# A change to a kernel

A Trainium2 kernel in raw Bass. Each change is traced through the code before it is run; then its result is given, and at the end why.

## The inputs

From the reference program:

~~~python
kernel_name = 'mk_gnn_ffn_d1_gnn_r8_e2c68f'
~~~

The reference program's inputs, by name, type and shape:

~~~text
x: float32 [1250, 512]
src: int32 [21250]
dst: int32 [21250]
edge_attr_20: float32 [21250, 20]
edge_attr_3: float32 [21250, 3]
edge_weight: float32 [21250]
L0_gnn_W_in2f_s: float32 [128, 128]
L0_gnn_W_in2f_v: float32 [128, 128]
L0_gnn_Wf1: float32 [20, 128]
L0_gnn_bf1: float32 [128]
L0_gnn_Wf2: float32 [128, 768]
L0_gnn_bf2: float32 [768]
L0_gnn_W1_s: float32 [256, 128]
L0_gnn_W1_v: float32 [256, 128]
L0_gnn_W2_s: float32 [128, 128]
L0_gnn_W2_v: float32 [128, 128]
L0_ffn_w_gating: float32 [512, 16]
L0_ffn_w1: float32 [16, 512, 256]
L0_ffn_w2: float32 [16, 256, 512]
~~~

## The kernel

This version passes the check below. Parts that the changes do not touch are left out, as marked.

~~~python
import concourse.bass as bass
from concourse import mybir
from contextlib import ExitStack
import numpy as np
F32 = mybir.dt.float32
BF16 = mybir.dt.bfloat16
I32 = mybir.dt.int32
U32 = mybir.dt.uint32
ALU = mybir.AluOpType
ACT = mybir.ActivationFunctionType
AX = mybir.AxisListType
N = 1250
E = 21250
D = 512
C = 128
NRBF = 20
P = 125
NC = N // P
SPLIT = 112
EC = E // P
HALF = 4
NB = 2 * NC
BIG, SMALL = (P + 1) // 2, P // 2
COLS = 64
LAG = 2
TILES = (E + NB * 127) // 128
# ... lines 27 to 33 left out
R_W, R_U, R_DST, R_SRC = 20, 21, 24, 25
KS = 5
KS_ACT = 5
FULL = NC
# ... lines 38 to 43 stand in the diff
TB = 128
XD = 6
EMOST = -(-CAP // TB)
ETILES = (2 * N + NE * (TB - 1)) // TB
ESLOT = 4 * HID + 2 * D
ESLOTS = 14
EBASE = 3584 - ESLOT
EWITHIN = "a place in the ring of experts' weights, worked out from a count of at most 15"
LN2 = float(np.log(2.0))
EPS = 1e-5
Y0 = float(1.0 / np.sqrt(4.0 * np.pi))
# ... lines 55 to 58 left out
def wait_if(eng, sem, value):
    if isinstance(value, int) and value <= 0:
        return
    eng.wait_ge(sem, value)
# ... lines 63 to 68 left out
def build(nc, x_in, src_in, dst_in, ea_in, ev_in, ew_in, win_s, win_v, wf1_in, bf1_in, wf2_in, bf2_in,
          w1s_in, w1v_in, w2s_in, w2v_in, wg_in, we1_in, we2_in, out):
    ctx = ExitStack()
    with ctx:
        def sb(name, shape, dt=F32):
            return ctx.enter_context(nc.sbuf_tensor(name, shape, dt))
        def sem(name):
            return ctx.enter_context(nc.semaphore(name))
# ... lines 77 to 92 left out
        node_tab = nc.dram_tensor("node_tab", [N, D], F32).ap()
        edge_tab = nc.dram_tensor("edge_tab", [E + 1, REC], F32).ap()
        y_tab = nc.dram_tensor("y_tab", [N, D], F32).ap()
        iota_f = sb("iota_f", [128, 256])
        EARLY = EC * (REC + 4 + 3) + KS * (128 + 2 * WIDE)
        ROWS = 3 * ESLOT + XD * D + 2 * D + 2 * D
# ... lines 99 to 102 left out
        front = carve(part_of_big(EBASE + ESLOT, 3 * ESLOT))
        region = part_of_big(EBASE + 6 * ESLOT, 5 * ESLOT)
        shared = part_of_big(EBASE + 11 * ESLOT, max(EARLY, ROWS))
        edge_w = front(P, [EC])
# ... lines 107 to 116 stand in the diff
        wf2 = sb("wf2", [C, 4, C])
        bf2_raw = sb("bf2_raw", [C, 4])
# ... lines 119 to 122 left out
        step_diff = sb("step_diff", [128, 128])
        bf2_split = sb("bf2_split", [128, 4, C], BF16)
# ... lines 125 to 132 stand in the diff
        rstd = sb("rstd", [P, NC])
# ... lines 134 to 140 stand in the diff
        ea = region[0:P, o:o + EC * NRBF].rearrange("p (k f) -> p k f", f=NRBF)
        o += EC * NRBF
        ind_flat = region[0:P, o:o + NB * EC]
        ind = ind_flat.rearrange("p (b k) -> p b k", b=NB)
        o += NB * EC
        incl_flat = region[0:P, o:o + NB * EC]
        incl = incl_flat.rearrange("p (b k) -> p b k", b=NB)
        assert o + NB * EC <= NB * 4 * C
        bin_reset = carve(work)(P, [NB, EC])
        ev = front(P, [EC, 3])
        ew = front(P, [EC])
# ... lines 152 to 158 left out
        cnt = sb("cnt", [P, 8, NB])
# ... lines 160 to 190 left out
        spT = sb("spT", [C, 2, P])
        vT = sb("vT", [C, 2, 3, P])
# ... lines 193 to 199 stand in the diff
        masks = late(P, [2, NC + 1, NE], BF16)
        elane_oh = late(P, [2, NC, 128])
# ... lines 202 to 204 left out
        kept = small(P, [2, NE])
        tiles_i = small(P, [2, NE], I32)
        tiles_f = small(P, [3, NE])
        place_i = small(P, [3, 2, NC], I32)
        place = small(P, [2, 2, NC])
        before = small(1, [2, ETILES])
        cp1 = sb("cp1", [P, NC])
# ... lines 212 to 227 left out
        ps = ctx.enter_context(nc.psum_tensor("ps", [128, 8, 512], F32))
# ... lines 229 to 235 left out
        s_win = sem("s_win")
        s_winf = sem("s_winf")
        s_pool_const = sem("s_pool_const")
        s_dve = sem("s_dve")
        s_stats = sem("s_stats")
        s_sqrt = sem("s_sqrt")
        s_norm = sem("s_norm")
# ... lines 243 to 247 left out
        s_tabsb = sem("s_tabsb")
        s_tabst = [sem(f"s_tabst{b}") for b in range(2)]
        s_wprep = sem("s_wprep")
# ... lines 251 to 257 left out
        s_cntmm = sem("s_cntmm")
# ... lines 259 to 264 left out
        s_slots = sem("s_slots")
# ... lines 266 to 298 left out
        s_aTv = sem("s_aTv")
        s_aTa = sem("s_aTa")
        s_sv = sem("s_sv")
        s_spa = sem("s_spa")
        s_spT = sem("s_spT")
        s_vT = sem("s_vT")
# ... lines 305 to 320 stand in the diff
        s_einv = sem("s_einv")
        s_eidx = sem("s_eidx")
        s_we = [sem(f"s_we{e}") for e in range(NE)]
# ... lines 324 to 351 left out
        def twos(eng, count, step):
            for c in range(2):
                step(c, c, 0)
            with eng.Fori(1, count // 2) as i:
                for b in range(2):
                    step(2 * i + b, b, i)
        def ahead(eng, count, step):
            for c in range(2):
                step(c, c, 0, lambda k: True)
            with eng.Fori(1, count // 2 - 1) as i:
                for b in range(2):
# ... lines 363 to 368 stand in the diff
        def in_two(eng, to, of, done):
            for rows in (slice(0, SPLIT), slice(SPLIT, P)):
                eng.dma_start(to[rows], of[rows]).then_inc(done, 16)
        @block.sync
        def _(sp):
# ... lines 374 to 378 left out
            sp.dma_start(wf2_raw, wf2_in[:, 0:4 * C]).then_inc(s_win, 16)
            sp.dma_start(bf2_raw[:].rearrange("c (h o) -> c h o", o=2),
                         bf2_in[0:4 * C].rearrange("(h c o) -> c h o", h=2, o=2)).then_inc(s_win, 16)
            sp.dma_start(w1_raw[:, 0, :, :], w1s_in.rearrange("(f t) c -> f t c", t=2)).then_inc(s_win, 16)
# ... lines 383 to 394 stand in the diff
            sp.wait_ge(s_recv, 1)
            for rows in (slice(0, SPLIT), slice(SPLIT, P)):
# ... lines 397 to 400 left out
            sp.dma_start(agg, zero[:].unsqueeze(1).broadcast_to([128, NB, 4 * C])).then_inc(s_agg0, 16)
# ... lines 402 to 406 left out
            def load_second(e):
                sp.dma_start(part_of_big(place_of(e) + 4 * HID, 2 * D).rearrange("p (a d) -> p a d", a=2),
                             we2_in[e:e + 1, :, :].rearrange("o (a p) d -> p (o a) d", p=128)).then_inc(s_we[e], 16)
            def load_expert(e):
                load_first(e)
# ... lines 412 to 417 stand in the diff
                sp.wait_ge(s_acc, HALF * PEEL + 24 * e)
                load_first(e)
# ... lines 420 to 423 left out
            for c in range(NC):
                sp.wait_ge(s_x1, c + 1)
                for rows in (slice(0, SPLIT), slice(SPLIT, P)):
# ... lines 427 to 430 left out
            def store_y(c, b, n):
                wait_apart(sp, s_yn, c + 1, s_sp_tick)
                sp.dma_start(y_tab[bass.ds(P * c, SPLIT), :], xn[0:SPLIT, b, :]).then_inc(s_yst[b], 16)
                sp.dma_start(y_tab[bass.ds(P * c + SPLIT, P - SPLIT), :], xn[SPLIT:P, b, :]).then_inc(s_yst[b], 16)
# ... lines 435 to 445 left out
        def _(pool):
            pc = [0]
            def link(ins):
                pc[0] += 1
                ins.then_inc(s_pool_step, 1)
                pool.wait_ge(s_pool_step, pc[0])
            g_ = nc.gpsimd
# ... lines 453 to 457 left out
            g_.memset(bin_reset, 1.0).then_inc(s_reset, 1)
            pool.wait_ge(s_reset, 1)
            g_.memset(bin_reset[:, :, 0:1], 0.0).then_inc(s_reset, 1)
# ... lines 461 to 464 left out
            g_.memset(ident[:], 0.0).then_inc(s_pool_const, 1)
            g_.memset(tri[:], 1.0).then_inc(s_pool_const, 1)
            g_.memset(ones[:], 1.0).then_inc(s_pool_const, 1)
            g_.memset(ones3[:], 1.0).then_inc(s_pool_const, 1)
# ... lines 469 to 473 left out
            g_.memset(wf1[:], 0.0).then_inc(s_zeros, 1)
            g_.memset(bf2_split[:], 0.0).then_inc(s_zeros, 1)
            g_.memset(zero[:], 0.0).then_inc(s_zero, 1)
# ... lines 477 to 479 left out
            g_.iota(landed[:], pattern=[[16, (ETILES - 1) // 2], [0, 2]], base=16, channel_multiplier=0).then_inc(s_pool_const, 1)
# ... lines 481 to 483 left out
            link(g_.affine_select(out=step_diff[:], in_=step_diff[:], compare_op=ALU.not_equal, fill=-0.5, base=1,
                                  pattern=[[-1, 128]], channel_multiplier=1))
            g_.affine_select(out=step_diff[:], in_=step_diff[:], compare_op=ALU.not_equal, fill=0.5, base=-127,
                             pattern=[[-128, 128]], channel_multiplier=1).then_inc(s_pool_const, 1)
            pool.wait_ge(s_pool_const, 12)
            link(g_.tensor_tensor(group[:], ident[0:12, 0:4], ident[0:12, 4:8], ALU.add))
            link(g_.tensor_tensor(group[:], group[:], ident[0:12, 8:12], ALU.add))
            pool.wait_ge(s_evin, 96)
            link(g_.tensor_tensor(sq, ev, ev, ALU.mult))
            link(g_.tensor_tensor(nrm[:, 1, :], sq[:, :, 0], sq[:, :, 1], ALU.add))
# ... lines 494 to 500 stand in the diff
                ins = g_.tensor_copy(bf2_parts[:, j, :], bf2_b[:, j, :])
                if j < 2:
# ... lines 503 to 508 stand in the diff
                    which = idx_all[:, HALF * q:HALF * q + HALF]
                else:
                    which = idx16[:, m4, :]
                for t in range(REST if is_last(q) else HALF):
                    nc.gpsimd.indirect_dma_start(
                        rec[:, m4, t, :], None, edge_tab,
                        bass.IndirectOffsetOnAxis(ap=which[:, t:t + 1], axis=0)).then_inc(s_recin[m4], 16)
# ... lines 516 to 528 left out
            for b in range(2):
                pool.wait_ge(s_tabst[b], 32 * (NC // 2))
# ... lines 531 to 542 left out
            def gather_tokens(p):
                wait_if(pool, s_xdT, p - XD + 1)
                nc.gpsimd.indirect_dma_start(
                    xd[:, p % XD, :], None, y_tab,
                    bass.IndirectOffsetOnAxis(ap=eidx[:, p:p + 1], axis=0)).then_inc(s_xdin[p % XD], 16)
# ... lines 548 to 567 left out
        def _(act):
            chain = [0]
            def link(ins):
# ... lines 571 to 591 stand in the diff
            def norm_x(c, b):
                wait_if(act, s_xnT, c - 1)
                nc.scalar.activation(xn[:, b, :], x[:, bass.ds(c, 1), :].rearrange("p o d -> p (o d)"), ACT.Identity,
                                     bias=shift[:, bass.ds(c, 1)], scale=rstd[:, bass.ds(c, 1)]).then_inc(s_xn, 1)
            def copy_xT(c, b):
                act.wait_ge(s_xnT, c + 1)
                wait_if(act, s_tabmm, c - 1)
                nc.scalar.copy(xT[:, b, :], ps[:, 6 + b, 0:4 * P]).then_inc(s_xT, 1)
# ... lines 600 to 606 stand in the diff
            norm_x(0, 0)
            norm_x(1, 1)
            copy_xT(0, 0)
            def project(c, b, n, more):
                if more(1):
                    copy_xT(c + 1, 1 - b)
                if more(2):
# ... lines 614 to 620 left out
            for part, of in enumerate((0, 2, 1, 3)):
                ins = nc.scalar.activation(bf2_split[0:12, part, :], ps[0:12, 2, 256:384], ACT.Copy,
                                           scale=group[:, of:of + 1])
            ins.then_inc(s_wprep, 1)
            act.wait_ge(s_lane, 1)
            def lane_step(j, b):
                act.wait_ge(s_invmm, FULL + j - 1)
                for k in range(KS):
                    ins = nc.scalar.activation(lane_oh[:, b, k, :], iota_f[0:P, 0:128], ACT.Sign,
                                               bias=lane_half[:, bass.ds(KS * (FULL + j) + k, 1)])
                ins.then_inc(s_laneoh, 1)
            with act.Fori(0, (STEPS - FULL) // 2) as i:
                for b in range(2):
# ... lines 634 to 639 stand in the diff
                act.wait_ge(s_recT, q + 1)
                wait_if(act, s_hmm, q)
                nc.scalar.copy(fT, ps[:, 6, 0:128]).then_inc(s_fT, 1)
            def softplus_exp(q):
                act.wait_ge(s_hmm, q + 1)
                wait_if(act, s_h, q)
                nc.scalar.activation(sp_t[:, 0, :], ps[:, 7, :], ACT.Abs, bias=bf1[:, 0:1]).then_inc(s_act, 1)
                nc.scalar.activation(sp_t[:, 2, :], ps[:, 7, :], ACT.Relu, bias=bf1[:, 0:1]).then_inc(s_hread, 1)
                act.wait_ge(s_act, 2 * q + 1)
                nc.scalar.activation(sp_t[:, 1, :], sp_t[:, 0, :], ACT.Exp, scale=-1.0).then_inc(s_act, 1)
            def softplus_ln(q):
                act.wait_ge(s_act, 2 * q + 2)
                nc.scalar.activation(sp_t[:, 0, :], sp_t[:, 1, :], ACT.Ln, bias=1.0).then_inc(s_sp, 1)
            def scaled(q, m4, t):
                act.wait_ge(s_sc, HALF * q + t + 1)
                for i in range(3):
                    ins = nc.scalar.activation(msg[:, t, 5 + i, :], msg[:, t, 8, :], ACT.Copy,
                                               scale=rec[:, m4, t, R_U + i:R_U + i + 1])
                ins.then_inc(s_msga, 1)
            def weigh(q, m4, t):
                if t == 0:
                    act.wait_ge(s_lanes, q + 1)
                wait_if(act, s_scat, HALF * (q - 2) + t + 1)
# ... lines 663 to 669 stand in the diff
            softplus_ln(0)
# ... lines 671 to 692 left out
            def copy_aT(c, b):
# ... lines 694 to 700 stand in the diff
                nc.scalar.activation(sT[:, 0, :], ps[:, 7, 0:P], ACT.Abs).then_inc(s_act, 1)
                nc.scalar.activation(sT[:, 2, :], ps[:, 7, 0:P], ACT.Relu).then_inc(s_sread, 1)
                act.wait_ge(s_act, chain[0] + 2 * c + 1)
                nc.scalar.activation(sT[:, 1, :], sT[:, 0, :], ACT.Exp, scale=-1.0).then_inc(s_act, 1)
                act.wait_ge(s_act, chain[0] + 2 * c + 2)
                nc.scalar.activation(sT[:, 0, :], sT[:, 1, :], ACT.Ln, bias=1.0).then_inc(s_spa, 1)
                if more(2):
                    copy_aT(c + 2, b)
            copy_aT(0, 0)
            copy_aT(1, 1)
# ... lines 711 to 738 stand in the diff
                nc.scalar.activation(hs[:, b, :], ps[:, 2 + b, 0:HID], ACT.Relu).then_inc(s_hs, 1)
            def scale(p, b):
                act.wait_ge(s_eo, p + 1)
                wait_if(act, s_added[b], 16 * (p // 2))
                nc.scalar.activation(yo[:, b, :], ps[:, 5 + b, :], ACT.Copy, scale=egate[:, p:p + 1]).then_inc(s_yo, 1)
            relu(0, 0)
            act.wait_ge(s_egate, 1)
            for p in range(ETILES):
                if p + 1 < ETILES:
                    relu(p + 1, (p + 1) % 2)
                scale(p, p % 2)
        @block.vector
        def _(dve):
            chain = [0]
            def link(ins):
                chain[0] += 1
                ins.then_inc(s_dve, 1)
                dve.wait_ge(s_dve, chain[0])
            v = nc.vector
            def norm_scales(which):
# ... lines 759 to 765 left out
                v.tensor_tensor(ln_t[:, 2, :], ln_t[:, 4, :], ln_t[:, 5, :], ALU.add).then_inc(s_stats, 1)
            def norm_finish(which):
                link(v.reciprocal(ln_t[:, 4, :], ln_t[:, 3, :]))
                link(v.tensor_tensor(ln_t[:, 5, :], ln_t[:, 2, :], ln_t[:, 4, :], ALU.mult))
                link(v.tensor_tensor(ln_t[:, 4, :], ln_t[:, 5, :], ln_t[:, 3, :], ALU.add))
                link(v.tensor_scalar(ln_t[:, 5, :], ln_t[:, 4, :], 0.5, None, ALU.mult))
                link(v.reciprocal(rstd[:], ln_t[:, 5, :]))
                v.scalar_tensor_tensor(shift[:], ln_t[:, 0, :], -0.5, rstd[:], ALU.mult, ALU.mult).then_inc(s_norm, 1)
# ... lines 774 to 783 left out
            v.tensor_copy(cnt[:, 0, :], incl[:, :, EC - 1]).then_inc(s_rowtot, 1)
            dve.wait_ge(s_xin, 32)
            with dve.Fori(0, NC) as c:
                v.bn_stats(stats[:, bass.ds(c, 1), :].rearrange("p o s -> p (o s)"),
                           x[:, bass.ds(c, 1), :].rearrange("p o d -> p (o d)")).then_inc(s_dve, 1)
# ... lines 789 to 792 left out
            dve.wait_ge(s_cntmm, 1)
# ... lines 794 to 800 stand in the diff
            v.engine_nop().then_inc(s_tiles, 1)
            dve.wait_ge(s_sqrt, 2)
            norm_finish(0)
            for c in range(NB):
                v.scalar_tensor_tensor(incl[:, c, :], incl[:, c, :], cnt[:, 5, c:c + 1], ind[:, c, :],
                                       ALU.add, ALU.mult).then_inc(s_slotv, 1)
            dve.wait_ge(s_cum_b, 1)
            link(v.tensor_scalar(cum_b[:], ps[0:NB, 0, 64:65], float(LAG), None, ALU.add))
            v.tensor_scalar(cum_le[:], iota_f[0:NB, 0:SLOTCOLS], cum_b[:, 0:1], None, ALU.is_ge).then_inc(s_cum_le, 1)
            link(v.scalar_tensor_tensor(slot_i[:, 0, :], bucketf, -float(P), srcf, ALU.mult, ALU.add))
# ... lines 811 to 831 left out
            dve.wait_ge(s_sqrt, 1)
# ... lines 833 to 842 left out
            dve.wait_ge(s_slots, 1)
# ... lines 844 to 898 left out
            def lanes_of(q, m4, n4):
# ... lines 900 to 903 left out
                v.tensor_tensor(to, iota_f[:, 0:COLS].unsqueeze(1).broadcast_to([128, count, COLS]),
                                rec[:, m4, 0:count, R_SRC:R_SRC + 1].broadcast_to([128, count, COLS]),
                                ALU.is_equal).then_inc(s_lanes, 1)
# ... lines 907 to 924 left out
            def copy_aT(c, b):
# ... lines 926 to 932 stand in the diff
                v.tensor_copy(vT[:, b, :, :], ps[:, 4 + c % 3, P:4 * P].rearrange("p (i n) -> p i n", i=3)).then_inc(s_vT, 1)
                if more(2):
                    copy_aT(c + 2, b)
                dve.wait_ge(s_spa, c + 1)
# ... lines 937 to 945 stand in the diff
            copy_aT(1, 1)
            each(NC, chunk)
# ... lines 948 to 974 stand in the diff
            link(v.tensor_reduce(gs[:, 3, :], g[:, 0, :, :], AX.X, ALU.max))
            link(v.tensor_tensor(g[:, 2, :, :], g[:, 0, :, :], by_expert(gs[:, 3, :]), ALU.is_equal))
            first_of(1, g[:, 2, :, :])
            v.engine_nop().then_inc(s_masks, 1)
            link(v.tensor_reduce(gs[:, 0, :], g[:, 1, :, :], AX.X, ALU.add))
            link(v.reciprocal(gs[:, 2, :], gs[:, 0, :]))
            link(v.tensor_tensor(gs[:, 3, :], gs[:, 3, :], gs[:, 2, :], ALU.mult))
            link(v.tensor_tensor(gs[:, 6, :], gs[:, 2, :], gs[:, 3, :], ALU.add))
# ... lines 983 to 988 stand in the diff
            def by_choice(a):
                return a.broadcast_to([P, 2, NC, NE])
            link(v.tensor_scalar(kept[:, 1, :], cum[:, 0, NC, :], float(CAP), None, ALU.min))
            link(v.tensor_tensor(g[:, 4:6, :, :], cum[:, :, 0:NC, :], by_choice(kept.unsqueeze(2)), ALU.add))
            link(v.tensor_tensor(tiles_f[:, 0, :], cum[:, 1, NC, :], kept[:, 1, :], ALU.add))
# ... lines 994 to 1000 stand in the diff
                                 by_choice(tiles_f[:, 0, :].unsqueeze(1).unsqueeze(1)), ALU.add))
            link(v.tensor_tensor(g[:, 8:10, :, :], g[:, 8:10, :, :], g[:, 6:8, :, :], ALU.mult))
            link(v.tensor_reduce(gs[:, 8:10, :], g[:, 8:10, :, :], AX.X, ALU.add))
            link(v.scalar_tensor_tensor(gs[:, 9, :], gs[:, 3, :], 0.0, gs[:, 9, :], ALU.is_gt, ALU.mult))
            slot1, gate = gs[:, 8:10, :], gs[:, 2:4, :]
# ... lines 1006 to 1028 left out
            v.tensor_scalar(at_expert[:], before[:, 0, :], float(EBASE + ESLOT), None, ALU.add).then_inc(s_at, 1)
# ... lines 1030 to 1055 left out
        def _(pe):
            mm = nc.tensor.matmul
# ... lines 1058 to 1065 stand in the diff
                    ins = nc.tensor.transpose(ps[:, bank, P * m:P * m + P], part, ident[0:P, 0:P])
                ins.then_inc(signal, 1)
# ... lines 1068 to 1071 left out
            def invert(s, b, lanes_of_act=True):
# ... lines 1073 to 1076 left out
                for k in range(KS):
                    ins = mm(ps[:, bank, 0:2 * WIDE], lane_oh[:, b, k, :], tile_oh[:, b, k, :].bitcast(BF16),
# ... lines 1079 to 1081 left out
            def project(c, b, n, more):
                if more(1):
                    xn_T(c + 1, 1 - b)
# ... lines 1085 to 1092 stand in the diff
                    pe.wait_ge(s_slotv, c + 1)
                    ins = mm(ps[0:P, 2, 0:EC], ident[0:P, 0:P], incl[:, c, :], start=c == 0, stop=c == NB - 1)
                if last == NB:
                    ins.then_inc(s_slotsum, 1)
            pe.wait_ge(s_tiles, 1)
            mm(ps[0:NB, 0, 64:65], cnt[:, 2, :], ident[0:P, 0:1], start=True, stop=True).then_inc(s_cum_b, 1)
            slots_of(0, NB)
            pe.wait_ge(s_cum_le, 1)
            mm(ps[0:1, 0, 128:128 + SLOTCOLS], ones[0:NB, 0:1], cum_le[:], start=True, stop=True).then_inc(s_bucket, 1)
# ... lines 1102 to 1108 left out
            nc.tensor.transpose(ps[0:12, 2, 256:384], bf2_parts[:].rearrange("c j g -> c (j g)"), ident[:]).then_inc(s_bf2T, 1)
# ... lines 1110 to 1113 left out
                    invert(2 * i + b, b)
            invert(STEPS - 2, 0)
# ... lines 1116 to 1121 stand in the diff
                nc.tensor.transpose(ps[:, 6, 0:128], rec[:, m4, :, :].rearrange("p t r -> p (t r)"),
                                    ident[:]).then_inc(s_recT, 1)
            def hidden(q):
                pe.wait_ge(s_fT, q + 1)
                wait_if(pe, s_hread, q)
                for t in range(HALF):
                    ins = mm(ps[:, 7, 128 * t:128 * t + 128], wf1[:, t, :], fT, start=True, stop=True)
# ... lines 1129 to 1137 left out
            def sum_edges(q, m4, t):
# ... lines 1139 to 1144 left out
                for part in range(2):
                    for half in range(2):
                        ins = mm(ps[COLS * half:COLS * half + COLS, 2 + t, 256 * part:256 * part + 256], lanes,
# ... lines 1148 to 1161 stand in the diff
                filters(q, b, 2)
                sum_edges(q, m4, 0)
# ... lines 1164 to 1171 left out
                sum_edges(q, m4, 3)
            halves(pe, step)
# ... lines 1174 to 1184 stand in the diff
                pe.wait_ge(s_aTv, c + 1)
                pe.wait_ge(s_aTa, c + 1)
                wait_if(pe, s_x1, c - 2)
                wait_if(pe, s_sread, c)
                mm(ps[:, 7, 0:P], w1[:, 0, 0, :], aT[:, b, 0, :], start=True, stop=False)
                mm(ps[:, 7, 0:P], w1[:, 0, 1, :], aT[:, b, 4, :], start=False, stop=True)
                mm(ps[:, 4 + c % 3, P:4 * P], w1[:, 1, 0, :], aT[:, b, 5:8, :].rearrange("p m n -> p (m n)"),
                   start=True, stop=False)
                mm(ps[:, 4 + c % 3, P:4 * P], w1[:, 1, 1, :], aT[:, b, 1:4, :].rearrange("p m n -> p (m n)"),
                   start=False, stop=True).then_inc(s_sv, 1)
# ... lines 1195 to 1203 stand in the diff
                    sums_T(c + 2, b)
                if more(1):
                    products(c + 1, 1 - b)
                outputs(c, b)
            sums_T(0, 0)
# ... lines 1209 to 1238 stand in the diff
            mm(cum, tri_b[:], masks, start=True, stop=False)
            for c in range(NC):
                ins = mm(cum[:, :, c + 1:NC + 1, :], ones_b[:], masks[:, :, c:c + 1, :].broadcast_to([P, 2, NC - c, NE]),
                         start=False, stop=c == NC - 1)
            ins.then_inc(s_cum, 1)
            for a in range(2):
                pe.wait_ge(s_eoh, a + 1)
                for c in range(NC):
                    ins = mm(ps[:, 6, 0:2 * ETILES], elane_oh[:, a, c, :],
# ... lines 1248 to 1316 left out
~~~

## The check

Each version is built for the chip and then run in the instruction-level simulator with its race detector on. The run must end, and the outputs must be finite and agree with the reference within bounds. A version can fail by a data race, a semaphore race, a deadlock, NaN or inf, wrong values, a read of memory that it has not written, or a refusal by the build. The simulator fills memory that was never written with NaN and refuses most reads of bytes that still belong to an earlier tile. The race detector takes semaphore waits and drains, with what follows from them, as order. Queue order serves between TensorE's matmuls and transposes, except in the row-tile case below; on another engine it does not order a compute instruction's write after an earlier compute instruction's read, whatever the distance. It also counts as data races, when nothing orders them, two engines on one PSUM bank and 32-partition quadrant, reads included; two matmuls from different row tiles of one tiling mode into one bank and quadrant; and two Pool instructions in which different Q7 cores both read or both write the same 16 partitions, the cores being counted from each operand's start partition. A wait on an engine's compute instruction covers its earlier compute instructions. Most reads of SBUF or PSUM bytes last written under another tensor's name are refused, padding included.

## Change 1, to the kernel above

~~~diff
--- before.py
+++ after.py
@@ -38,6 +38,7 @@
 SLICE = EC // NC
 STEPS = EC // KS
 NE = 16
+CW = C + NE
 WITHIN = "the smaller of a count of thresholds and the last bucket"
 CAP = min(N, N * 4 // NE)
 HID = 256
@@ -107,10 +108,9 @@
         part_f = sb("part_f", [128, 1])
         ident = sb("ident", [128, 128])
         tri = sb("tri", [P, P])
-        ones = sb("ones", [P, P])
+        ones = sb("ones", [128, 128])
         ones3 = sb("ones3", [128, 128], BF16)
-        win_s_sb = sb("win_s_sb", [C, C])
-        win_v_sb = sb("win_v_sb", [C, C])
+        winx = sb("winx", [C, 4, CW])
         wf1 = sb("wf1", [128, HALF, C])
         bf1 = sb("bf1", [C, 1])
         wf2_raw = front(C, [4 * C])
@@ -125,8 +125,9 @@
         w1_raw = front(C, [2, 2, C])
         w1 = sb("w1", [C, 2, 2, C])
         w2_raw = front(C, [2, C])
-        w2 = sb("w2", [C, 2, C])
-        wg = sb("wg", [C, 4, NE])
+        w2x = sb("w2x", [C, 4, CW])
+        gate_w = front(C, [4, NE])
+        w2T = front(C, [2, C])
         x = sb("x", [P, NC, D])
         stats = sb("stats", [P, NC, 6])
         ln_t = sb("ln_t", [P, 6, NC])
@@ -134,7 +135,11 @@
         shift = sb("shift", [P, NC])
         xn = sb("xn", [P, 2, D])
         xT = sb("xT", [128, 2, 4 * P])
-        tab_sb = front(P, [2, D])
+        tab_sb = front(P, [2, 4, CW])
+        xw_parts = front(P, [NC, 4, NE])
+        xw = sb("xw", [P, NC, NE])
+        lg = sb("lg", [P, NC, NE])
+        lg_v = sb("lg_v", [P, NE])
         assert NB * 4 * C == 5 * ESLOT
         agg = region.rearrange("p (b m) -> p b m", b=NB)
         o = 0
@@ -193,7 +198,6 @@
         tri_b = sb("tri_b", [P, P], BF16)
         ones_b = sb("ones_b", [P, P], BF16)
         tile_iota = sb("tile_iota", [P, ETILES])
-        lgT = sb("lgT", [NE, NC, P])
         late = carve(part_of_big(EBASE + 11 * ESLOT, 3 * ESLOT))
         g = late(P, [10, NC, NE])
         gs = late(P, [16, NC])
@@ -305,16 +309,19 @@
         s_o = sem("s_o")
         s_x1 = sem("s_x1")
         s_yn = sem("s_yn")
-        s_ynT = sem("s_ynT")
-        s_yT = sem("s_yT")
+        s_xwp = sem("s_xwp")
+        s_xw = sem("s_xw")
+        s_neg = sem("s_neg")
+        s_gatemm = sem("s_gatemm")
+        s_gatew = sem("s_gatew")
+        s_wwmm = sem("s_wwmm")
+        s_ww = sem("s_ww")
+        s_lgv = sem("s_lgv")
         s_yst = [sem(f"s_yst{b}") for b in range(2)]
-        s_lgmm = sem("s_lgmm")
-        s_lg = sem("s_lg")
         s_gmax = sem("s_gmax")
         s_gexp = sem("s_gexp")
         s_masks = sem("s_masks")
         s_lateconst = sem("s_lateconst")
-        s_lgT = sem("s_lgT")
         s_sread = sem("s_sread")
         s_cum = sem("s_cum")
         s_eoh = sem("s_eoh")
@@ -363,6 +370,8 @@
                     step(2 * i + b, b, i, lambda k: True)
             for c in range(count - 2, count):
                 step(c, c % 2, c // 2, lambda k, c=c: c + k < count)
+        def last_part(b):
+            return ps[0:P, 0, 320:320 + CW] if b else ps[0:P, 1, 0:CW]
         def each(count, step):
             for c in range(count):
                 step(c, c % 2, c // 2, lambda k, c=c: c + k < count)
@@ -383,12 +392,13 @@
             sp.dma_start(w1_raw[:, 1, :, :], w1v_in.rearrange("(f t) c -> f t c", t=2)).then_inc(s_win, 16)
             sp.dma_start(w2_raw[:, 0, :], w2s_in).then_inc(s_win, 16)
             sp.dma_start(w2_raw[:, 1, :], w2v_in).then_inc(s_win, 16)
-            sp.dma_start(wg[:], wg_in.rearrange("(a f) e -> f a e", f=C)).then_inc(s_win, 16)
             in_two(sp, ea, ea_in.rearrange("(p k) f -> p k f", k=EC), s_eain)
             def store_tab(c, b, n):
                 wait_apart(sp, s_tabsb, c + 1, s_sp_tick)
-                sp.dma_start(node_tab[bass.ds(P * c, SPLIT), :], tab_sb[0:SPLIT, b, :]).then_inc(s_tabst[b], 16)
-                sp.dma_start(node_tab[bass.ds(P * c + SPLIT, P - SPLIT), :], tab_sb[SPLIT:P, b, :]).then_inc(s_tabst[b], 16)
+                sp.dma_start(node_tab[bass.ds(P * c, SPLIT), :].rearrange("p (m d) -> p m d", m=4),
+                             tab_sb[0:SPLIT, b, :, 0:C]).then_inc(s_tabst[b], 16)
+                sp.dma_start(node_tab[bass.ds(P * c + SPLIT, P - SPLIT), :].rearrange("p (m d) -> p m d", m=4),
+                             tab_sb[SPLIT:P, b, :, 0:C]).then_inc(s_tabst[b], 16)
             twos(sp, NC, store_tab)
             sp.wait_ge(s_recf, NC)
             sp.wait_ge(s_recw, 1)
@@ -412,6 +422,8 @@
                 load_second(e)
             sp.wait_ge(s_idx, 1)
             sp.wait_ge(s_wprep, 1)
+            sp.wait_ge(s_ww, 1)
+            sp.wait_ge(s_xw, 1)
             for b in range(2):
                 sp.wait_ge(s_tabst[b], 32 * (NC // 2))
             for e in range(5):
@@ -494,7 +506,7 @@
             g_.tensor_tensor(nrm[:, 0, :], nrm[:, 1, :], sq[:, :, 2], ALU.add).then_inc(s_nrm2, 1)
             g_.tensor_copy(rec_all[:, :, R_W], ew)
             g_.tensor_copy(rec_all[:, :, R_DST].bitcast(I32), dst_i).then_inc(s_recw, 1)
-            pool.wait_ge(s_win, 16 * 7)
+            pool.wait_ge(s_win, 16 * 6)
             rest = bf2_raw[:]
             for j in range(3):
                 link(g_.tensor_copy(bf2_b[:, j, :], rest))
@@ -503,6 +515,15 @@
                     link(g_.tensor_tensor(bf2_rest[:, j, :], rest, bf2_b[:, j, :], ALU.subtract))
                     rest = bf2_rest[:, j, :]
             ins.then_inc(s_bf2, 1)
+            for c in range(NC):
+                pool.wait_ge(s_tabsb, c + 1)
+                g_.tensor_copy(xw_parts[:, c, :, :], tab_sb[:, c % 2, :, C:CW]).then_inc(s_xwp, 1)
+            pool.wait_ge(s_xwp, NC)
+            link(g_.tensor_tensor(xw_parts[:, :, 0:2, :], xw_parts[:, :, 0:2, :], xw_parts[:, :, 2:4, :], ALU.add))
+            link(g_.tensor_tensor(xw_parts[:, :, 0, :], xw_parts[:, :, 0, :], xw_parts[:, :, 1, :], ALU.add))
+            pool.wait_ge(s_norm, 1)
+            g_.tensor_tensor(xw[:], xw_parts[:, :, 0, :], ln_t[:, 5, :].unsqueeze(2).broadcast_to([P, NC, NE]),
+                             ALU.mult).then_inc(s_xw, 1)
             def gather_rec(q, m4, n4, n2):
                 wait_apart(pool, s_scat, HALF * (q - 3), s_pool_tick)
                 if isinstance(q, int):
@@ -571,21 +592,24 @@
                 chain[0] += 1
                 ins.then_inc(s_act, 1)
                 act.wait_ge(s_act, chain[0])
-            act.dma_start(win_s_sb[:], win_s).then_inc(s_winf, 16)
-            act.dma_start(win_v_sb[:], win_v).then_inc(s_winf, 16)
+            act.dma_start(winx[:, 0, 0:C], win_s).then_inc(s_winf, 16)
+            act.dma_start(winx[:, 1:4, 0:C], win_v.unsqueeze(1).broadcast_to([C, 3, C])).then_inc(s_winf, 16)
+            act.dma_start(winx[:, 0, C:CW], wg_in[0:C, :]).then_inc(s_winf, 16)
+            act.dma_start(winx[:, 1:4, C:CW], wg_in[C:D, :].rearrange("(c i) e -> c i e", i=3)).then_inc(s_winf, 16)
             act.dma_start(bf1[:], bf1_in.rearrange("(c a) -> c a", a=1)).then_inc(s_winf, 16)
             act.wait_ge(s_zeros, 1)
             for t in range(HALF):
                 act.dma_start(wf1[REC * t:REC * t + NRBF, t, :], wf1_in).then_inc(s_wf1in, 16)
             act.wait_ge(s_nrm2, 1)
             nc.scalar.activation(nrm[:, 1, :], nrm[:, 0, :], ACT.Sqrt).then_inc(s_sqrt, 1)
-            act.wait_ge(s_win, 16 * 7)
+            act.wait_ge(s_win, 16 * 6)
             for part, (first, odd) in enumerate(((0, 0), (2 * C, 0), (0, 1), (2 * C, 1))):
                 nc.scalar.copy(wf2[:, part, :], wf2_raw[:, first + odd:first + 2 * C:2])
             both = 1.0 / np.sqrt(2.0 * C) / np.sqrt(float(C))
             for kind, odd, scale in ((0, 0, Y0), (0, 1, Y1 / np.sqrt(3.0)), (1, 0, Y1), (1, 1, Y0)):
                 nc.scalar.mul(w1[:, kind, odd, :], w1_raw[:, kind, odd, :], float(scale * both))
-            nc.scalar.mul(w2[:], w2_raw, float(1.0 / np.sqrt(float(C))))
+            nc.scalar.mul(w2x[:, 0, 0:C], w2_raw[:, 0, :], float(1.0 / np.sqrt(float(C))))
+            nc.scalar.mul(w2x[:, 1:4, 0:C], w2_raw[:, 1:2, :].broadcast_to([C, 3, C]), float(1.0 / np.sqrt(float(C))))
             act.wait_ge(s_stats, 1)
             nc.scalar.activation(ln_t[:, 3, :], ln_t[:, 2, :], ACT.Sqrt).then_inc(s_sqrt, 1)
             act.wait_ge(s_norm, 1)
@@ -600,7 +624,9 @@
             def copy_tab(c, b, n):
                 act.wait_ge(s_tabmm, c + 1)
                 wait_if(act, s_tabst[b], 32 * n)
-                nc.scalar.copy(tab_sb[:, b, :], ps[0:P, 4 + b, :]).then_inc(s_tabsb, 1)
+                wait_if(act, s_xwp, c - 1)
+                nc.scalar.copy(tab_sb[:, b, 0:3, :].rearrange("p m d -> p (m d)"), ps[0:P, 4 + b, 0:3 * CW])
+                nc.scalar.copy(tab_sb[:, b, 3, :], last_part(b)).then_inc(s_tabsb, 1)
             def copy_features_of(c):
                 nc.scalar.copy(rec_all[:, bass.ds(SLICE * c, SLICE), 0:NRBF],
                                ea[:, bass.ds(SLICE * c, SLICE), :]).then_inc(s_recf, 1)
@@ -634,6 +660,13 @@
                     lane_step(2 * i + b, b)
             act.wait_ge(s_invmm, STEPS)
             nc.scalar.copy(idx_f[:], ps[:, 1, 0:2 * WIDE]).then_inc(s_steps, 1)
+            act.wait_ge(s_slots, 1)
+            nc.scalar.activation(step_diff[:], ident[:], ACT.Copy, scale=0.0, bias=-1.0 / D).then_inc(s_neg, 1)
+            act.wait_ge(s_gatemm, 1)
+            nc.scalar.copy(gate_w.rearrange("c m e -> c (m e)"), ps[:, 5, 0:4 * NE])
+            nc.scalar.copy(w2T.rearrange("c k d -> c (k d)"), ps[:, 5, C:3 * C]).then_inc(s_gatew, 1)
+            act.wait_ge(s_wwmm, 1)
+            nc.scalar.copy(w2x[:, :, C:CW], ps[:, 5, 3 * C:3 * C + 4 * NE].rearrange("c (m e) -> c m e", m=4)).then_inc(s_ww, 1)
             def copy_index(q, m4):
                 nc.scalar.copy(idx16[:, m4, :], idx_all[:, bass.ds(HALF * (q + 4), HALF)]).then_inc(s_idx16, 1)
             def copy_features(q):
@@ -663,7 +696,7 @@
                 slot = HALF * (m4 % 2) + t
                 nc.scalar.activation(onehot[:, slot, :], lanes[:, slot, :], ACT.Copy,
                                      scale=rec[:, m4, t, R_W:R_W + 1]).then_inc(s_onehot, 1)
-            act.wait_ge(s_winf, 48)
+            act.wait_ge(s_winf, 80)
             act.preload_act_table_set("natural_log_exp_and_others")
             copy_features(0)
             softplus_exp(0)
@@ -694,7 +727,7 @@
                 act.wait_ge(s_aggT, c + 1)
                 wait_if(act, s_sv, c - 1)
                 nc.scalar.copy(aT[:, b, :, BIG:P].rearrange("p (h m) n -> p h m n", h=2),
-                               ps[:, 2 * b + 1, :].rearrange("p (m h n) -> p h m n", m=4, h=2)[:, :, :, 0:SMALL]).then_inc(s_aTa, 1)
+                               ps[:, (2 * c + 1) % 3, :].rearrange("p (m h n) -> p h m n", m=4, h=2)[:, :, :, 0:SMALL]).then_inc(s_aTa, 1)
             def chunk(c, b, n, more):
                 act.wait_ge(s_sv, c + 1)
                 wait_if(act, s_spT, c)
@@ -711,28 +744,18 @@
             each(NC, chunk)
             chain[0] += 2 * NC
             nc.scalar.copy(tri_b[:], tri[:])
-            nc.scalar.copy(ones_b[:], ones[:])
+            nc.scalar.copy(ones_b[:], ones[0:P, 0:P])
             nc.scalar.activation(tile_iota[:], iota_f[0:P, 0:ETILES], ACT.Copy, bias=1.0, scale=float(TB)).then_inc(s_lateconst, 1)
             act.wait_ge(s_stats, 2)
             nc.scalar.activation(ln_t[:, 3, :], ln_t[:, 2, :], ACT.Sqrt).then_inc(s_sqrt, 1)
             act.preload_act_table_set("natural_log_exp_and_others")
-            act.wait_ge(s_norm, 2)
+            act.wait_ge(s_gmax, 1)
+            nc.scalar.activation(g[:, 1, :, :], g[:, 0, :, :], ACT.Exp).then_inc(s_gexp, 1)
             def norm_y(c, b, n):
-                wait_if(act, s_ynT, c - 1)
                 wait_if(act, s_yst[b], 32 * n)
                 nc.scalar.activation(xn[:, b, :], x[:, bass.ds(c, 1), :].rearrange("p o d -> p (o d)"), ACT.Identity,
                                      bias=shift[:, bass.ds(c, 1)], scale=rstd[:, bass.ds(c, 1)]).then_inc(s_yn, 1)
-            def norm(c, b, n, more):
-                act.wait_ge(s_ynT, c + 1)
-                wait_if(act, s_lgmm, c - 1)
-                nc.scalar.copy(xT[:, b, :], ps[:, b, 0:4 * P]).then_inc(s_yT, 1)
-                if more(2):
-                    norm_y(c + 2, b, n + 1)
-            norm_y(0, 0, 0)
-            norm_y(1, 1, 0)
-            ahead(act, NC, norm)
-            act.wait_ge(s_gmax, 1)
-            nc.scalar.activation(g[:, 1, :, :], g[:, 0, :, :], ACT.Exp).then_inc(s_gexp, 1)
+            twos(act, NC, norm_y)
             def relu(p, b):
                 act.wait_ge(s_hid, p + 1)
                 wait_if(act, s_hT, p - 1)
@@ -794,7 +817,7 @@
             link(v.tensor_scalar(cnt_i[:], ps[0:P, 0, 32:32 + NB], 127.0, None, ALU.add))
             link(v.tensor_scalar(cnt_i[:], cnt_i[:], 7, None, ALU.arith_shift_right))
             link(v.tensor_copy(cnt[:, 1, :], cnt_i[:]))
-            link(v.tensor_tensor_scan(cnt[:, 2, :], ones[:, 0:NB], cnt[:, 1, :], 0.0, ALU.mult, ALU.add))
+            link(v.tensor_tensor_scan(cnt[:, 2, :], ones[0:P, 0:NB], cnt[:, 1, :], 0.0, ALU.mult, ALU.add))
             link(v.tensor_tensor(cnt[:, 3, :], cnt[:, 2, :], cnt[:, 1, :], ALU.subtract))
             link(v.tensor_scalar(cnt[:, 4, :], cnt[:, 3, :], 128.0, -1.0, ALU.mult, ALU.add))
             link(v.tensor_tensor(cnt[:, 5, :], cnt[:, 4, :], ps[0:P, 0, 0:NB], ALU.add))
@@ -926,7 +949,7 @@
                 dve.wait_ge(s_aggT, c + 1)
                 wait_if(dve, s_sv, c - 1)
                 v.tensor_copy(aT[:, b, :, 0:BIG].rearrange("p (h m) n -> p h m n", h=2),
-                              ps[:, 2 * b, :].rearrange("p (m h n) -> p h m n", m=4, h=2)[:, :, :, 0:BIG]).then_inc(s_aTv, 1)
+                              ps[:, (2 * c) % 3, :].rearrange("p (m h n) -> p h m n", m=4, h=2)[:, :, :, 0:BIG]).then_inc(s_aTv, 1)
             def chunk(c, b, n, more):
                 dve.wait_ge(s_sv, c + 1)
                 wait_if(dve, s_o, c - 1)
@@ -937,9 +960,13 @@
                 v.scalar_tensor_tensor(spT[:, b, :], sT[:, 2, :], -LN2, sT[:, 0, :], ALU.add, ALU.add).then_inc(s_spT, 1)
                 dve.wait_ge(s_o, c + 1)
                 xc = x[:, bass.ds(c, 1), :].rearrange("p o d -> p (o d)")
-                v.tensor_tensor(xc[:, 0:C], xc[:, 0:C], ps[0:P, 4 + c % 3, 0:C], ALU.add)
+                of_v = ps[0:P, 4 + c % 3, 0:3 * CW].rearrange("p (i d) -> p i d", i=3)
+                v.tensor_reduce(lg_v[:], of_v[:, :, C:CW].rearrange("p i e -> p e i"), AX.X, ALU.add).then_inc(s_lgv, 1)
+                v.tensor_tensor(xc[:, 0:C], xc[:, 0:C], ps[0:P, 3, 0:C], ALU.add)
+                dve.wait_ge(s_lgv, c + 1)
+                v.tensor_tensor(lg[:, c, :], lg_v[:], ps[0:P, 3, C:CW], ALU.add)
                 xv = xc[:, C:D].rearrange("p (d i) -> p i d", i=3)
-                v.tensor_tensor(xv, xv, ps[0:P, 4 + c % 3, C:D].rearrange("p (i d) -> p i d", i=3), ALU.add).then_inc(s_x1, 1)
+                v.tensor_tensor(xv, xv, of_v[:, :, 0:C], ALU.add).then_inc(s_x1, 1)
                 dve.wait_ge(s_x1, c + 1)
                 v.bn_stats(stats[:, bass.ds(c, 1), :].rearrange("p o s -> p (o s)"), xc).then_inc(s_dve, 1)
             copy_aT(0, 0)
@@ -948,27 +975,23 @@
             chain[0] += NC
             dve.wait_ge(s_dve, chain[0])
             norm_scales(1)
-            dve.wait_ge(s_sqrt, 3)
-            norm_finish(1)
-            link(v.tensor_scalar(cp1[:], iota_f[0:P, 0:NC], float(P), 1.0, ALU.mult, ALU.add))
-            link(v.tensor_scalar(cp1[:], cp1[:], part_f[0:P, 0:1], None, ALU.add))
-            link(v.memset(masks[:, :, NC, :], 0.0))
-            def logits(c, b, n):
-                dve.wait_ge(s_lgmm, c + 1)
-                v.tensor_copy(lgT[:, bass.ds(c, 1), :].rearrange("e o p -> e (o p)"), ps[0:NE, 2 + b, 0:P]).then_inc(s_lg, 1)
-            twos(dve, NC, logits)
             def by_expert(a):
                 return a.unsqueeze(2).broadcast_to([P, NC, NE])
             iota_e = iota_f[0:P, 0:NE].unsqueeze(1).broadcast_to([P, NC, NE])
-            lg = ps[0:P, 4, 0:NC * NE].rearrange("p (c e) -> p c e", c=NC)
-            dve.wait_ge(s_lgT, 1)
-            link(v.tensor_reduce(gs[:, 0, :], lg, AX.X, ALU.max))
-            v.tensor_tensor(g[:, 0, :, :], lg, by_expert(gs[:, 0, :]), ALU.subtract).then_inc(s_gmax, 1)
+            dve.wait_ge(s_xw, 1)
+            link(v.tensor_tensor(lg[:], lg[:], xw[:], ALU.add))
+            link(v.tensor_reduce(gs[:, 0, :], lg[:], AX.X, ALU.max))
+            link(v.tensor_tensor(g[:, 3, :, :], lg[:], by_expert(gs[:, 0, :]), ALU.subtract))
+            dve.wait_ge(s_sqrt, 3)
+            norm_finish(1)
+            dve.wait_ge(s_norm, 2)
+            v.tensor_tensor(g[:, 0, :, :], g[:, 3, :, :], by_expert(rstd[:]), ALU.mult).then_inc(s_gmax, 1)
             def first_of(a, same):
                 link(v.scalar_tensor_tensor(g[:, 3, :, :], same, -float(NE), iota_e, ALU.mult, ALU.add))
                 link(v.tensor_reduce(gs[:, 4 + a, :], g[:, 3, :, :], AX.X, ALU.min))
                 link(v.tensor_tensor(masks[:, a, 0:NC, :], g[:, 3, :, :], by_expert(gs[:, 4 + a, :]), ALU.is_equal))
-            link(v.tensor_tensor(g[:, 2, :, :], lg, by_expert(gs[:, 0, :]), ALU.is_equal))
+            link(v.memset(masks[:, :, NC, :], 0.0))
+            link(v.tensor_tensor(g[:, 2, :, :], lg[:], by_expert(gs[:, 0, :]), ALU.is_equal))
             first_of(0, g[:, 2, :, :])
             dve.wait_ge(s_gexp, 1)
             link(v.scalar_tensor_tensor(g[:, 0, :, :], masks[:, 0, 0:NC, :], 0.0, g[:, 1, :, :], ALU.is_equal, ALU.mult))
@@ -983,6 +1006,8 @@
             link(v.tensor_scalar(gs[:, 6, :], gs[:, 6, :], 1e-9, None, ALU.add))
             link(v.reciprocal(gs[:, 7, :], gs[:, 6, :]))
             link(v.tensor_tensor(gs[:, 2:4, :], gs[:, 2:4, :], gs[:, 7:8, :].broadcast_to([P, 2, NC]), ALU.mult))
+            link(v.tensor_scalar(cp1[:], iota_f[0:P, 0:NC], float(P), 1.0, ALU.mult, ALU.add))
+            link(v.tensor_scalar(cp1[:], cp1[:], part_f[0:P, 0:1], None, ALU.add))
             link(v.memset(kept[:, 0, :], 0.0))
             dve.wait_ge(s_cum, 1)
             cum = ps[0:P, 5, 0:2 * (NC + 1) * NE].rearrange("p (a c e) -> p a c e", a=2, c=NC + 1)
@@ -994,7 +1019,7 @@
             link(v.tensor_scalar(tiles_i[:, 0, :], tiles_f[:, 0, :], float(CAP), float(TB - 1), ALU.min, ALU.add))
             link(v.tensor_scalar(tiles_i[:, 1, :], tiles_i[:, 0, :], 7, None, ALU.arith_shift_right))
             link(v.tensor_scalar(tiles_f[:, 1, :], tiles_i[:, 1, :], 1.0, float(TB), ALU.max, ALU.mult))
-            link(v.tensor_tensor_scan(tiles_f[:, 2, :], ones[:, 0:NE], tiles_f[:, 1, :], 1.0, ALU.mult, ALU.add))
+            link(v.tensor_tensor_scan(tiles_f[:, 2, :], ones[0:P, 0:NE], tiles_f[:, 1, :], 1.0, ALU.mult, ALU.add))
             link(v.tensor_tensor(tiles_f[:, 0, :], tiles_f[:, 2, :], tiles_f[:, 1, :], ALU.subtract))
             link(v.scalar_tensor_tensor(g[:, 6:8, :, :], g[:, 4:6, :, :], float(CAP), masks[:, :, 0:NC, :], ALU.is_lt, ALU.mult))
             link(v.tensor_tensor(g[:, 8:10, :, :], g[:, 4:6, :, :],
@@ -1058,8 +1083,8 @@
             pe.wait_ge(s_pool_const, 12)
             pe.wait_ge(s_rowtot, 1)
             mm(ps[0:P, 0, 0:NB], tri[:], cnt[:, 0, :], start=True, stop=True)
-            mm(ps[0:P, 0, 32:32 + NB], ones[:], cnt[:, 0, :], start=True, stop=True).then_inc(s_cntmm, 1)
-            pe.wait_ge(s_winf, 48)
+            mm(ps[0:P, 0, 32:32 + NB], ones[0:P, 0:P], cnt[:, 0, :], start=True, stop=True).then_inc(s_cntmm, 1)
+            pe.wait_ge(s_winf, 80)
             def transposes_of_xn(b, bank, signal):
                 for m in range(4):
                     part = xn[:, b, 0:C] if m == 0 else xn[:, b, C + m - 1:D:3]
@@ -1085,8 +1110,8 @@
                 pe.wait_ge(s_xT, c + 1)
                 wait_if(pe, s_tabsb, c - 1)
                 for m in range(4):
-                    ins = mm(ps[0:P, 4 + b, C * m:C * m + C], xT[:, b, P * m:P * m + P],
-                             (win_s_sb if m == 0 else win_v_sb)[:], start=True, stop=True)
+                    ins = mm(ps[0:P, 4 + b, CW * m:CW * m + CW] if m < 3 else last_part(b), xT[:, b, P * m:P * m + P],
+                             winx[:, m, :], start=True, stop=True)
                 ins.then_inc(s_tabmm, 1)
             def slots_of(first, last):
                 for c in range(first, last):
@@ -1116,6 +1141,20 @@
             invert(STEPS - 1, 1)
             pe.wait_ge(s_steps, 1)
             mm(ps[:, 3, 0:2 * WIDE], step_diff[:], idx_f[:], start=False, stop=True).then_inc(s_slots, 1)
+            pe.wait_ge(s_tabsb, NC)
+            pe.wait_ge(s_wprep, 1)
+            for k in range(2):
+                nc.tensor.transpose(ps[:, 5, C * (k + 1):C * (k + 2)], w2x[:, k, 0:C], ident[:])
+            pe.wait_ge(s_neg, 1)
+            gate = ps[:, 5, 0:4 * NE].rearrange("c (m e) -> c m e", m=4)
+            mm(gate, ident[:], winx[:, :, C:CW], start=True, stop=False)
+            for m in range(4):
+                ins = mm(gate, step_diff[:], winx[:, m:m + 1, C:CW].broadcast_to([C, 4, NE]), start=False, stop=m == 3)
+            ins.then_inc(s_gatemm, 1)
+            pe.wait_ge(s_gatew, 1)
+            mm(ps[:, 5, 3 * C:3 * C + NE], w2T[:, 0, :], gate_w[:, 0, :], start=True, stop=True)
+            mm(ps[:, 5, 3 * C + NE:3 * C + 4 * NE], w2T[:, 1, :], gate_w[:, 1:4, :].rearrange("c m e -> c (m e)"),
+               start=True, stop=True).then_inc(s_wwmm, 1)
             def records(q, m4, n4):
                 pe.wait_ge(s_recin[m4], 64 * n4 + 16 * (REST if is_last(q) else HALF))
                 wait_if(pe, s_fT, q)
@@ -1148,14 +1187,13 @@
                                  msg[:, t, 4 * half + 2 * part:4 * half + 2 * part + 2, :].rearrange("p m c -> p (m c)"),
                                  start=True, stop=True)
                 ins.then_inc(s_scat, 1)
-            pe.wait_ge(s_tabsb, NC)
-            pe.wait_ge(s_wprep, 1)
             pe.wait_ge(s_wf1in, 64)
             records(0, 0, 0)
             hidden(0)
             records(1, 1, 0)
             filters(0, 0, 0)
             filters(0, 0, 1)
+            pe.wait_ge(s_ww, 1)
             def step(q, m4, n4, n2):
                 b = m4 % 2
                 hidden(q + 1)
@@ -1174,11 +1212,13 @@
             sum_edges(HALVES, HALVES % 4, 0)
             pe.wait_ge(s_acc, TILES)
             def sums_T(c, b):
-                wait_if(pe, s_aTv, c - 1)
-                wait_if(pe, s_aTa, c - 1)
                 for k in range(2):
+                    if k == 0:
+                        wait_if(pe, s_aTa, c - 1)
+                    else:
+                        wait_if(pe, s_aTv, c)
                     for m in range(4):
-                        ins = nc.tensor.transpose(ps[:, 2 * b + k, C * m:C * m + C], agg[:, 2 * c + k, C * m:C * m + C],
+                        ins = nc.tensor.transpose(ps[:, (2 * c + k) % 3, C * m:C * m + C], agg[:, 2 * c + k, C * m:C * m + C],
                                                   ident[:])
                 ins.then_inc(s_aggT, 1)
             def products(c, b):
@@ -1195,9 +1235,10 @@
             def outputs(c, b):
                 pe.wait_ge(s_spT, c + 1)
                 pe.wait_ge(s_vT, c + 1)
-                mm(ps[0:P, 4 + c % 3, 0:C], spT[:, b, :], w2[:, 0, :], start=True, stop=True)
+                wait_if(pe, s_x1, c)
+                mm(ps[0:P, 3, 0:CW], spT[:, b, :], w2x[:, 0, :], start=True, stop=True)
                 for i in range(3):
-                    ins = mm(ps[0:P, 4 + c % 3, C * (i + 1):C * (i + 2)], vT[:, b, i, :], w2[:, 1, :], start=True, stop=True)
+                    ins = mm(ps[0:P, 4 + c % 3, CW * i:CW * (i + 1)], vT[:, b, i, :], w2x[:, 1 + i, :], start=True, stop=True)
                 ins.then_inc(s_o, 1)
             def chunk(c, b, n, more):
                 if more(2):
@@ -1209,30 +1250,6 @@
             sums_T(1, 1)
             products(0, 0)
             each(NC, chunk)
-            def yn_T(c, b):
-                pe.wait_ge(s_yn, c + 1)
-                wait_if(pe, s_yT, c - 1)
-                for m in range(4):
-                    ins = nc.tensor.transpose(ps[:, b, P * m:P * m + P], xn[:, b, C * m:C * m + C], ident[0:P, 0:P])
-                ins.then_inc(s_ynT, 1)
-            def logits(c, b, n, more):
-                if more(1):
-                    yn_T(c + 1, 1 - b)
-                pe.wait_ge(s_yT, c + 1)
-                wait_if(pe, s_lg, c - 1)
-                for m in range(4):
-                    ins = mm(ps[0:NE, 2 + b, 0:P], wg[:, m, :], xT[:, b, P * m:P * m + P], start=m == 0, stop=m == 3)
-                ins.then_inc(s_lgmm, 1)
-                if c > 0:
-                    logits_T(c - 1)
-            def logits_T(c):
-                pe.wait_ge(s_lg, c + 1)
-                ins = nc.tensor.transpose(ps[0:P, 4, NE * c:NE * c + NE], lgT[:, c, :], ident[0:NE, 0:NE])
-                if c == NC - 1:
-                    ins.then_inc(s_lgT, 1)
-            yn_T(0, 0)
-            each(NC, logits)
-            logits_T(NC - 1)
             pe.wait_ge(s_lateconst, 1)
             pe.wait_ge(s_masks, 1)
             cum = ps[0:P, 5, 0:2 * (NC + 1) * NE].rearrange("p (a c e) -> p a c e", a=2, c=NC + 1)
~~~

### Trace

1. Hunks in order.
 - CW = C + NE = 144. `ones` grows to [128,128]. `winx` [C,4,144] replaces two weights, and `w2x`, `gate_w`, `w2T` replace `w2`, `wg`.
 - `tab_sb` becomes [2,4,CW]; `xw_parts`, `xw`, `lg`, `lg_v` are new; `lgT` goes.
 - Five semaphores go and eight come. `last_part(b)` is bank 1 cols 0:144 or bank 0 cols 320:464.
 - SP: the `wg` load goes, the table store takes 0:C of each block, and the expert loads also wait on `s_ww` and `s_xw`.
 - Pool: `s_win` 96, a copy loop, then sums into `xw`.
 - ACT: loads into `winx`, `w2x`, two-part `copy_tab`, gate preparation, aT bank (2c+1)%3, and a shorter norm of y.
 - DVE: aT bank (2c)%3, logits in the chunk, softmax input from `lg`.
 - PE: wider projections, gate products in bank 5, sums in three banks, outputs in bank 3 and 4+c%3; the yn and logit loops go.

2. Counts. `s_win` has wf2_raw, bf2, two w1 and two w2 loads: 6×16 = 96, matching both waits. `s_winf` has four `winx` loads and bf1: 80, matching ACT and PE. The four loads write all of `winx`: 0:C and C:CW of block 0 and of blocks 1:4.

3. Space. `winx` +1280 B, `w2x` over `w2` and `wg` +1024, `xw` and `lg` 640 each, `lg_v` 64, `ones` +12: 3660 B. `lgT` gave 10·125·4 = 5000 B, so named SBUF shrinks. `front` holds 6144 floats; the printed pieces sum to 170+512+512+256+1152+64+256+640+510+170 = 4242. The other front pieces are left out.

4. PSUM widths. Three parts fill 432 columns of bank 4+b and the fourth fits its own bank. In the gate work, 0:64, 128:384 and 384:448 of bank 5 are disjoint. By the Trainium skill's PSUM page, a start flag clears bits and not data, so the transposes in 128:384 survive the gate group's start. The gate group opens and closes with no other start in bank 5.

5. Does `last_part(0)` in bank 1 destroy the inversion sums that `idx_f` reads there? ACT's sign lanes start at `FULL + j` and `step_diff` turns bank 1's result into one-hot differences added to bank 3. That points to bank 1 for ACT's lanes only, after step FULL = NC; the line choosing `bank` is left out. Such a matmul needs `lane_oh` from ACT, issued after the table copies, and that wait covers them.

6. Bank 0 cols 320:464 are written for odd c. DVE reads counts, `cum_b` and the bucket row in the same bank. The first two are ordered: `s_cum_le` follows them and PE waits on it. For the bucket row, the reading line and PE's call of `project` are left out, so no conflict can be shown. With c = 3, `wait_if(pe, s_tabsb, 2)` covers ACT's copy of c = 1, whose increment sits on the second copy.

7. `tab_sb` reuse: for c = 2 ACT waits `s_tabst[0]` ≥ 32 and `s_xwp` ≥ 1; for c = 9, `s_xwp` ≥ 8. Pool's copy c waits `s_tabsb` ≥ c+1. Could this circle? ACT needs only the copy of c−2, and Pool's earlier waits are on loads and constants. It drains. Pool's in-place sums are each linked, and every core stays on its own 16 partitions.

8. Gate algebra. `step_diff` becomes −1/512 everywhere after `s_slots`, which PE raises on its last read. The five matmuls give each gate row minus the mean of all 512. Since xn has zero mean, xn·wg equals xn times the centred gate; times `ln_t[:, 5, :]`, the reciprocal of rstd, it is x times the centred gate. The strided layout `(c i) e` agrees with `xn[:, b, C + m - 1:D:3]`.

9. w2 products. The transposes put w2 as [d, c]; as stationary operand this gives w2·gate [c,e], for the scalar block and three vector blocks, scaled as w2 is. ACT writes it to `w2x[:, :, C:CW]`, and PE waits `s_ww` before the main steps. Handshakes gatemm, gatew, wwmm keep ACT and PE apart in bank 5; before them PE waits `s_tabsb` NC.

10. Ring reuse. SP waits `s_ww` (after reads of `gate_w`, `w2T`) and `s_xw` (after `xw_parts`) before experts land. Neither depends on an expert load.

11. Is Pool's read of `ln_t[:, 5, :]` ordered before DVE's `norm_scales(1)`, which rewrites it? `dve.wait_ge(s_xw, 1)` comes after `norm_scales(1)`, so it does not help. Pool issues its record gathers after the `xw` instruction, and the whole edge phase, `s_acc`, and the chunks depend on those gathers. Whether a completion of such a gather covers the earlier Pool instruction rests on `wait_apart` with `s_pool_tick` and on left-out Pool lines. This stays the thinnest order of the change, not a shown fault.

12. Three-bank sums. c=0: banks 0,1; c=1: 2,0; c=2: 1,2; c=9: 0,1. The k=0 write of c reuses the bank ACT read for c−2, covered by `s_aTa` ≥ c−1. The k=1 write reuses the bank DVE read for c−1, covered by `s_aTv` ≥ c. In flight, ACT c−1 is in bank (2c+2)%3 and DVE c−1 in (2c+1)%3; k=0 is in 2c%3. Disjoint.

13. Deadlock there? In PE chunk c, `sums_T(c+2)` needs DVE's `copy_aT(c+1)`, done in DVE chunk c−1 before it waits for `s_spa`. That needs `s_sv` ≥ c and `s_aggT` ≥ c+2, both already raised, and DVE chunk c−2, whose `s_o` is raised. `outputs(c)` waits `s_x1` ≥ c, needing only outputs(c−1). It moves.

14. Outputs. Bank 3 is rewritten after `s_x1` ≥ c, which follows both DVE reads of it. Bank 4+c%3 is written after `s_vT`, and `products` waits `s_x1` ≥ c−2. `lg_v` is read before the `s_x1` that DVE itself awaits, so the next chunk's write is ordered. Each DVE instruction has one PSUM input.

15. Softmax. `g[:, 3]` is read for `g[:, 0]` without a link, then rewritten in `first_of`; the linked `memset` of `masks` lies between and its wait covers the read. `rstd` and `shift` are covered by `s_norm` 2, then by `s_gmax` for ACT, so removing ACT's `s_norm` wait is safe. `twos` gives `norm_y` n = c//2: c=2 waits 32, c=9 waits 128. `cp1` moves later but before the slots.

16. Removed loops. PE's cum matmuls wait `s_masks`, after all DVE reads of bank 5. Nothing printed still waits on a removed semaphore.

17. Forecast: a pass is likely. The riskiest access is Pool's `ln_t[:, 5, :]` read against `norm_scales(1)`, closed only through the gathers behind it. Next is bank 0 during the projections; the rotating banks close through `wait_if(pe, s_aTv, c)`. If it fails, a data race comes first.

Verdict before the run: it passes the check (chance of passing: 69 in 100).

### Result

The version failed with a data race.

~~~text
RaceCondition: Single-core race (core 0)
WRITE(ln_t) without proper synchronization with prior op READ(ln_t) which is Pool instruction #56, but this WRITE is only synchronized with Pool instructions through #55.
Prior Instruction I-362 :  PL TensorTensor wait:S[s_norm]>=1 out=[dt.float32@xw_set:[[160, 125], [1, 160]]] in=[dt.float32@big_set+6506:[[35328, 125], [64, 10], [1, 16]], dt.float32@ln_t_set+50:[[60, 125], [1, 10], [0, 16]]] op=AluOpType.mult  update:S[s_xw]++1
Current Instruction I-5286 : DVE TensorTensor wait:S[s_dve]>=64 out=[dt.float32@ln_t_set+50:[[60, 125], [1, 10]]] in=[dt.float32@ln_t_set+40:[[60, 125], [1, 10]], dt.float32@ln_t_set+40:[[60, 125], [1, 10]]] op=AluOpType.mult  update:S[s_dve]++1
~~~

## Trying a fix

Step 11 named this pair but called it no shown fault: Pool #56, I-362, reads `ln_t[:, 5, :]` at offset 50; I-5286, likely in `norm_scales(1)`, rewrites it, ordered only through Pool #55. The repair needs the change's own existing wait on `s_xw` before that call; its value 1 counts #56.

~~~diff
--- before.py
+++ after.py
@@ -975,9 +975,9 @@
             chain[0] += NC
             dve.wait_ge(s_dve, chain[0])
+            dve.wait_ge(s_xw, 1)
             norm_scales(1)
             def by_expert(a):
                 return a.unsqueeze(2).broadcast_to([P, NC, NE])
             iota_e = iota_f[0:P, 0:NE].unsqueeze(1).broadcast_to([P, NC, NE])
-            dve.wait_ge(s_xw, 1)
             link(v.tensor_tensor(lg[:], lg[:], xw[:], ALU.add))
             link(v.tensor_reduce(gs[:, 0, :], lg[:], AX.X, ALU.max))
~~~

The moved wait puts the completion of Pool's last read of `ln_t[:, 5, :]` before every write in `norm_scales(1)`, and still precedes DVE's read of `xw`. No circle arises: `s_xw` needs only `s_norm` 1, the table copies and earlier Pool work. No count or space changes. The remaining risk is a second fault that the first hid, in the softmax rewrite, the final values or a left-out line, so a pass is likely but not sure. Chance of passing: 82 in 100.

The patched version passed the check.

The run confirms that the wait on `s_xw` in front of `norm_scales(1)` closes the reported race and leaves no other that the check reports; the patched version was not run on a chip. It is a cure: the existing wait moves, and none is added. It gives up only the freedom of `norm_scales(1)` to start before `xw` is done. The body of `norm_scales` is partly left out, hence the try's "likely"; but the wait moved over the instructions of that call alone and the race went, so the rewrite stands there.

## Why change 1 failed

The stated check takes waits and drains, with what follows from them, as order, so a write after another engine's read needs a chain that covers the read. Before the change no printed Pool line read `ln_t`, and the slice needed no wait on Pool.

On a chip the Trainium skill says engines are independent and synchronize only through semaphores. By its GPSIMD page an instruction's completion gates what waits on its semaphore and does not hold back the next Pool instruction. In practice the whole edge phase lies between the two, so actual corruption looks remote; whether a chip would be harmed is unclear, and not run.

The trace in hindsight. Step 11 found the exact pair and then let it go. It saw that the wait on `s_xw` "comes after `norm_scales(1)`, so it does not help", then leaned on the gathers behind `xw` and left the question to `wait_apart` and unprinted lines. What it needed was evidence that the completion of a later indirect DMA covers the earlier Pool compute instruction. The printed `gather_rec` attaches its increment to the DMA, `.then_inc(s_recin[m4], 16)`, and no printed Pool line waits on `s_xw` before it. With no such evidence in the printed lines, the order should have counted as missing.

Step 17 repeats the error with "closed only through the gathers behind it", though it rightly names a data race as the likely failure. Step 15 looked at `rstd` and `shift` but not at this slice. Bank 0 of step 6 is untouched by the repair, and the patched version passes with it.

To carry over. When a new compute instruction on another engine reads a buffer that is rewritten in a later phase, find what orders the read in front of the rewrite: a wait on that instruction's own semaphore or on a later compute instruction of its engine, or a chain of waits that leads back to one of these or to a drain of its engine behind the read. Do not count the completion of a DMA queued behind it as covering the read, unless the issuing engine waited for the read, or drained, before it issued the DMA.
